# A change to a kernel

A Trainium2 kernel in raw Bass. Each change is traced through the code before it is run; then its result is given, and at the end why.

## The kernel

This version passes the check below. Parts that the changes do not touch are left out, as marked.

~~~python
import concourse.bass as bass
from concourse import mybir
from contextlib import ExitStack
F32 = mybir.dt.float32
F16 = mybir.dt.float16
BF16 = mybir.dt.bfloat16
I32 = mybir.dt.int32
U32 = mybir.dt.uint32
ALU = mybir.AluOpType
ACT = mybir.ActivationFunctionType
AX = mybir.AxisListType
P = 128
D = 128
BATCH, SEQ = 4, 1024
TOK = BATCH * SEQ
NT = TOK // P
CH = 512
NCH = TOK // CH
TPC = CH // P
DMA = 16
BLANK = 8
NOWHERE = 65536
ROW = D + 2
class Stage:
    def __init__(self, nc, name):
        self.nc, self.name, self.stack, self.sems = nc, name, ExitStack(), []
# ... lines 27 to 33 left out
    def sb(self, name, shape, dt=F32):
        return self.stack.enter_context(self.nc.sbuf_tensor(f"{self.name}_{name}", shape, dt))
    def ps(self, name, shape, dt=F32):
        return self.stack.enter_context(self.nc.psum_tensor(f"{self.name}_{name}", shape, dt))
    def sem(self, name):
        self.sems.append(self.nc.alloc_semaphore(f"{self.name}_{name}"))
        return self.sems[-1]
# ... lines 41 to 43 left out
    def __init__(self, eng, sem):
        self.eng, self.sem, self.n = eng, sem, 0
# ... lines 46 to 55 left out
        cleared, made = st.sem("cleared"), st.sem("made")
# ... lines 57 to 64 left out
def layernorm_stage(nc, ident, x_d, x, xn, xnT):
    NG = 4
# ... lines 67 to 71 left out
        loaded = [st.sem(f"loaded{g}") for g in range(NG)]
# ... lines 73 to 119 left out
def wide_attention_stage(nc, ident, xnT, w_q, w_k, w_v, o_d, sums_d, inv_d, max_d, w_d):
    HD = 64
    heads = P // HD
    groups = w_q.shape[1] // P
    KT = SEQ // P
    NC = SEQ // CH
# ... lines 126 to 135 left out
    PARTS = ((0, 0), (0, 1), (1, 0))
# ... lines 137 to 140 left out
    OUT_PARTS = {(1, 4): 0, (1, 5): 1, (1, 6): 2, (1, 7): 3}
# ... lines 142 to 144 left out
    BLK = 32
    BLOCKS = P // BLK
    assert w_q.shape[1] == SEQ and NC == 2 and heads == 2 and NI % 2 == 0 and UPC == NPROB
    with Stage(nc, "attn0") as st:
# ... lines 149 to 159 left out
        w_in = prob[:].rearrange("p n h q -> p (n h q)")[:, 0:3 * SEQ].rearrange("p (n e) -> p n e", n=3)
# ... lines 161 to 172 left out
        in_loaded, shift_in = ([st.sem(f"{n}{s}") for s in range(2)] for n in ("in_loaded", "shift_in"))
        shift_out = st.sem("shift_out")
# ... lines 175 to 183 left out
        def inputs():
            tokens = [(xnT[:, b * SEQ:(b + 1) * SEQ], [x[:, b * SEQ:(b + 1) * SEQ] for x in x_all], X_SCALE) for b in range(BATCH)]
            return tokens[:1] + [(w_in[:, n, :], [part[:, n, :] for part in w_all], W_SCALE) for n in range(3)] + tokens[1:]
# ... lines 187 to 254 left out
        def _(pool):
# ... lines 256 to 279 left out
            def normalise(i, slot, part):
# ... lines 281 to 283 left out
                width = NC * CH // len(OUT_PARTS)
# ... lines 285 to 291 left out
        def _(pe):
# ... lines 293 to 358 left out
            def body(i, slot, first, final):
                def beside(u):
# ... lines 361 to 463 left out
        def _(dve):
# ... lines 465 to 469 left out
            def merge(i, c):
                dve.wait_ge(maxed, U * i + (c + 1) * PER_HALF)
                tiles = slice(c * TPC, (c + 1) * TPC)
# ... lines 473 to 488 left out
            def body(i, slot, first, final):
                def beside(u):
# ... lines 491 to 514 left out
            for n, (src, parts, scale) in enumerate(inputs()):
                dve.wait_ge(all_hi, n + 1)
                V.scalar_tensor_tensor(out=parts[1], in0=src, scalar=scale, in1=parts[0], op0=ALU.mult, op1=ALU.subtract
# ... lines 518 to 520 left out
            dve.wait_ge(consts, 4)
            for m in range(U - LEAD):
                maximum(0, m)
                if m == PER_HALF - 1:
                    merge(0, 0)
                elif m == PER_HALF:
# ... lines 527 to 544 stand in the diff
    TILES = U * PAIR
    NPROB = 4 * HG
    RING = 3
# ... lines 548 to 550 left out
    BLK = 32
    BEHIND = 2
    LOOPS = (NI - 2) // 2
    SENDS = 2 * NT // NI
# ... lines 555 to 562 stand in the diff
        out = st.sb("out", [P, NQ, CH])
        job = beside(st)
# ... lines 565 to 577 stand in the diff
        def item_beside(i, slot, k):
            return (i + 1, 1 - slot, k - LEAD) if k >= LEAD else (i, slot, k - LEAD + U)
        def iterations(eng, body):
            body(0, 0, True, False)
            with eng.Fori(0, LOOPS) as j:
                body(2 * j + 1, 1, False, False)
                body(2 * j + 2, 0, False, False)
# ... lines 585 to 605 stand in the diff
                    sp.dma_start(max_d[slot, c].rearrange("a (j q) -> a j q", j=BLOCKS)[:, j, :],
                                 nmaxT[j * BLK:j * BLK + HG * TPC, c, :]).then_inc(shift_out, DMA)
                sp.wait_ge(shift_out, DMA * BLOCKS * (NQ * i + c + 1))
                for n in range(PAIR):
                    row = n * ROWS + STACK
                    sp.dma_start(qe[row:row + 1, slot, :, c * CH:(c + 1) * CH],
                                 max_d[slot, c].rearrange("(a m n t) q -> n a m (t q)", a=1, m=NP, n=PAIR)[n]).then_inc(shift_in[slot], DMA)
            def store(i, half):
                b, g = i // NG, i % NG
                sp.wait_ge(read_out, NQ * i + half + 1)
                for first, count, dst in ((0, R, o_d), (R, 1, l_d)):
                    for h in range(HG):
                        sp.dma_start(dst.rearrange("(g h r) t -> h g r t", h=HG, r=count)[
                                         h, bass.ds(g, 1), :, bass.ds(b * SEQ + half * CH, CH)].rearrange("a r t -> (a r) t"),
                                     out[h * COL + first:h * COL + first + count, half, :]).then_inc(stored[half], DMA)
            def body(i, slot, first, final, aside):
# ... lines 622 to 631 stand in the diff
                aside()
# ... lines 633 to 645 stand in the diff
                body(2 * j + 2, 0, False, False, lambda: job.clear(sp, j))
            body(NI - 1, 1, False, True, lambda: job.clear(sp, LOOPS))
            store(NI - 1, 1)
            for half in range(NQ):
# ... lines 650 to 656 stand in the diff
                nc.gpsimd.memset(out[:, half, 0:1], 0.0).then_inc(stored[half], 1)
            def hold(n):
                pool.wait_ge(scored, U * (n // SENDS) + LEAD + n % SENDS * (U - LEAD) // SENDS)
            job.run(pool, nc, hold)
        @block.tensor
        def _(pe):
            mm = nc.tensor.matmul
            def look(i, slot, m, first):
                c, pair, t, half = m // HALF_ITEMS, m // KT % NP, m // HALF_ITEMS * TPC + m % KT // 2, m % 2
                if m == 0:
                    pe.wait_ge(loaded[slot], DMA * LOADS * (i // 2 + 1))
# ... lines 668 to 674 left out
            def scores(i, slot, k, first):
                s, pair = divmod(k, NP)
                c, t = divmod(s, KT)
                if s % KT == 0 and pair == 0:
                    pe.wait_ge(shift_in[slot], DMA * SHIFTS * (NQ * (i // 2) + c + 1))
                if not (first and k < 1):
                    pe.wait_ge(exped, TILES * i + max(PAIR * k - RING + PAIR, 0))
# ... lines 682 to 686 left out
            def weigh(i, slot, w, first):
                s, p = divmod(w, NP)
                c, t = divmod(s, KT)
                if p == 0:
                    pe.wait_ge(exped, TILES * i + HG * (s + 1))
                if w == 0:
                    pe.wait_ge(v_loaded[slot], DMA * HG * (i // 2 + 1))
                if t == 0 and p == 0 and not (first and c == 0):
                    pe.wait_ge(read_out, NQ * i + c)
                cols = slice(p * COLS, (p + 1) * COLS)
# ... lines 697 to 716 left out
        def _(act):
            def read(i, half):
                act.wait_ge(weighed, U * i + (half + 1) * KT * NP)
                act.wait_ge(stored[half], 1 + DMA * STORES * i)
                nc.scalar.activation(out[:, half, :], acc[:], ACT.Copy).then_inc(read_out, 1)
            def body(i, slot, first, final):
                for k in range(U):
                    act.wait_ge(scored, U * i + k + 1)
                    if k % NP == 0 and not (first and PAIR * k < NPROB):
                        act.wait_ge(weighed, U * i + k + NP - NP * NPROB // HG)
# ... lines 727 to 736 left out
        def _(dve):
# ... lines 738 to 743 left out
            def merge(i, c, any_before):
                tiles = slice(c * TPC, (c + 1) * TPC)
# ... lines 746 to 749 left out
                if any_before:
                    dve.wait_ge(shift_out, DMA * BLOCKS * (NQ * (i - 1) + c + 1))
                V.transpose(nmaxT[:, c, :], nmax[:, c, :]).then_inc(max_ready, 1)
            def body(i, slot, first, final):
                for k in range(U):
# ... lines 755 to 757 left out
                    maximum(n, m)
                    if m == U - 1:
# ... lines 760 to 770 stand in the diff
                    merge(0, 0, False)
            iterations(dve, body)
def broadcast_rows(vec, n=P):
    return vec.partition_broadcast(n)
def output_projection(nc, name, o_d, sums_d, scale, w, bias, residual, s, beside=None):
    KH = o_d.shape[0] // P
    with Stage(nc, name) as st:
# ... lines 778 to 780 left out
        sums = st.sb("sums", [P, 2, KH, CH]) if sums_d is not None else None
# ... lines 782 to 784 left out
        consts, inverted, divided = (st.sem(n) for n in ("consts", "inverted", "divided"))
# ... lines 786 to 799 left out
        def _(sp):
            if job:
                job.load(sp)
            sp.dma_start(wt[:], w.rearrange("(k p) d -> p k d", p=P)).then_inc(consts, DMA)
            sp.dma_start(bias_b[:], broadcast_rows(bias)).then_inc(consts, DMA)
            def load(i, slot, first):
                if not first:
                    sp.wait_ge(projected, i - 1)
                sp.dma_start(o[:, slot, :, :], o_d.rearrange("(k p) t -> p k t", p=P)[:, :, bass.ds(i * CH, CH)]
                             ).then_inc(o_loaded[slot], DMA)
                if sums_d is not None:
                    sp.dma_start(sums[:, slot, :, :], sums_d.rearrange("(k p) t -> p k t", p=P)[:, :, bass.ds(i * CH, CH)]
                                 ).then_inc(o_loaded[slot], DMA)
# ... lines 813 to 854 left out
def project_and_route_stage(nc, ident, o_d, w, bias, s, xnT, router, router_bias, cT_d, beside, gated):
    KH = o_d.shape[0] // P
    E = 32
    PARTS = 3
    with Stage(nc, "out0") as st:
# ... lines 860 to 865 left out
        parts = st.sb("parts", [P, NT, PARTS, E], BF16)
# ... lines 867 to 870 left out
        before = st.sb("before", [P, 8, 8])
# ... lines 872 to 879 left out
        consts, projected, biased, summed = (st.sem(n) for n in ("consts", "projected", "biased", "summed"))
        o_loaded = [st.sem(f"o_loaded{n}") for n in range(2)]
        names = ("router_in", "made", "table_stored", "w_turned", "w_ready", "logits", "route_step", "scored", "parts_ready", "b_turned", "b_copied")
        (router_in, made, stored, w_turned, w_ready, logits, route_step, scored, parts_ready, b_turned, b_copied) = (st.sem(n) for n in names)
# ... lines 884 to 947 left out
        def _(dve):
# ... lines 949 to 999 left out
            def weights():
# ... lines 1001 to 1044 left out
def combine_stage(nc, name, ident, x, s, s_norm, f_d, f_turned, f_norm, x_out, xn_d, xnT):
    NG = 4
# ... lines 1047 to 1051 left out
    with Stage(nc, name) as st:
# ... lines 1053 to 1060 left out
        consts, dve_step, f_tp = st.sem("consts"), st.sem("dve_step"), st.sem("f_tp")
        loaded = [st.sem(f"loaded{g}") for g in range(NG)]
# ... lines 1063 to 1065 left out
        turned, evacuated, stored = (st.sem(n) for n in ("turned", "evacuated", "stored"))
# ... lines 1067 to 1231 left out
    LOADS = 6
    def __init__(self, ctx, nc, weights):
        self.HT = 17
        self.weights = weights
        self.raw = ctx.enter_context(nc.sbuf_tensor("gated_raw", [P, 3, self.HT, P], F32))
    def load(self, sp, loaded):
        w_gate, w_up, w_down, sh_gate, sh_up, sh_down = self.weights
        for n, (src, sh) in enumerate(((w_gate, sh_gate), (w_up, sh_up), (w_down, sh_down))):
            own = self.raw[:, n, 0:self.HT - 1, :]
            if n < 2:
                sp.dma_start(own, src.rearrange("(k e) i h -> (e i) k h", e=2)).then_inc(loaded, DMA)
            else:
                sp.dma_start(own.rearrange("h k (e i) -> h (k e) i", e=2), src.rearrange("e h i -> h e i")).then_inc(loaded, DMA)
            sp.dma_start(self.raw[:, n, self.HT - 1, :], sh).then_inc(loaded, DMA)
def gated_experts_stage(nc, ident, xnT, cT_d, gated, fT):
    E = 32
    HT = 17
# ... lines 1249 to 1251 left out
    PARTS = ((0, 0), (0, 1), (1, 0))
# ... lines 1253 to 1434 left out
class ExpertWeights:
    LOADS = 1
    def __init__(self, ctx, nc, name, weights_d):
        self.weights_d = weights_d
        E, _, F = weights_d[0].shape
        self.w2 = ctx.enter_context(nc.sbuf_tensor(f"{name}_w2", [P, E * F], F32))
    def load(self, sp, loaded):
        w2_d = self.weights_d[2]
        sp.dma_start(self.w2[:].rearrange("p (k d) -> p k d", d=D), w2_d.rearrange("e (k p) d -> p (e k) d", p=P)).then_inc(loaded, DMA)
# ... lines 1444 to 1448 left out
class RowScatter:
    def __init__(self, st, held, send_d, share_d, xs_d, weights, blank_d=None):
        self.held, self.send_d, self.share_d, self.xs_d, self.weights, self.blank_d = held, send_d, share_d, xs_d, weights, blank_d
        self.share = st.sb("share", [P, 2, NT])
        self.send = st.sb("send", [P, 2, NT], I32)
        self.rows = st.sb("sent_rows", [P, NT, ROW])
        self.loaded, self.sent, self.weights_in = st.sem("send_loaded"), st.sem("sent"), st.sem("weights_in")
        self.copied, self.numbered = st.sem("rows_copied"), st.sem("numbered")
        if blank_d is not None:
            self.blank, self.blank_made, self.blanked = st.sb("blank", [P, BLANK * D]), st.sem("blank_made"), st.sem("blanked")
            self.experts, self.clears = weights.weights_d[0].shape[0], blank_d.shape[0] // (P * BLANK)
    def load(self, sp):
        sp.dma_start(self.send[:], self.send_d[:]).then_inc(self.loaded, DMA)
        sp.dma_start(self.share[:], self.share_d[:]).then_inc(self.loaded, DMA)
# ... lines 1463 to 1493 left out
class DividedProjection:
    AT = 4
    ROUNDS = NT // AT
    def __init__(self, st, nc, o_d, sums_d, inv_d, scale, w, bias, s):
        self.nc, self.o_d, self.sums_d, self.inv_d, self.scale, self.w, self.bias, self.s = nc, o_d, sums_d, inv_d, scale, w, bias, s
        self.heads = sums_d.shape[0]
        assert TOK == P // self.heads * CH
        self.o, self.inv, self.sums = st.sb("attn_o", [P, TOK]), st.sb("attn_inv", [P, NCH, CH]), st.sb("attn_sums", [P, CH])
        self.wt, self.bias_b = st.sb("attn_wt", [P, D]), st.sb("attn_bias", [P, D])
        self.w_in, self.sums_in, self.inv_out, self.o_in, self.inverted, self.scaled, self.divided, self.projected, self.summed = (
            st.sem(n) for n in ("w_in", "sums_in", "inv_out", "o_in", "inverted", "scaled", "divided", "proj_done", "proj_summed"))
        self.inv_in = [st.sem(f"inv_in{n}") for n in range(NCH)]
    def pieces(self, a):
        return a.rearrange("h (n t) -> (h n) t", n=P // self.heads)
    def tiles(self, r):
        return range(r * self.AT, (r + 1) * self.AT)
    def load(self, sp):
        sp.dma_start(self.sums[:], self.pieces(self.sums_d)).then_inc(self.sums_in, DMA)
        sp.dma_start(self.wt[:], self.w).then_inc(self.w_in, DMA)
        sp.dma_start(self.bias_b[:], broadcast_rows(self.bias)).then_inc(self.w_in, DMA)
        sp.dma_start(self.o[:], self.o_d[:]).then_inc(self.o_in, DMA)
# ... lines 1515 to 1522 left out
        V = self.nc.vector
# ... lines 1524 to 1546 left out
def sorted_experts_stage(nc, name, ident, blocks, xs_d, expert_d, weights, y_d, beside=None):
# ... lines 1548 to 1550 left out
    UNROLL = 4
    NL = blocks // UNROLL
    assert blocks % UNROLL == 0 and NL >= 3
    with Stage(nc, name) as st:
# ... lines 1555 to 1568 left out
        (consts, x_turned, x_copied, projected, gelu_done, summed, b2_ready, y_ready, b1_turned, b1_ready) = (st.sem(n) for n in names)
        stored, kept = st.sem("stored"), st.sem("kept")
        loaded, w1_in = ([st.sem(f"{n}{u}") for u in range(UNROLL)] for n in ("loaded", "w1_in"))
# ... lines 1572 to 1625 left out
        def _(pool):
# ... lines 1627 to 1629 left out
            def send(n):
# ... lines 1631 to 1687 left out
        def _(act):
# ... lines 1689 to 1693 left out
            def body(n, u, first, final):
# ... lines 1695 to 1699 left out
                for k in range(FT):
                    own = slice(k * P, (k + 1) * P)
                    nc.scalar.activation(hidT[:, s, own], up[:, s, own], ACT.Gelu, bias=b1[:, bass.ds(e * FT + k, 1)]).then_inc(gelu_done, 1)
# ... lines 1703 to 1709 left out
        def _(dve):
            V = nc.vector
            def finish(n, s):
# ... lines 1713 to 1715 left out
                V.tensor_scalar(b2_share[:, s, :], b2[:, bass.ds(e * D, D)], share, None, ALU.mult).then_inc(b2_ready, 1)
# ... lines 1717 to 1737 left out
                iterations(dve, with_division, attention)
            else:
                iterations(dve, body)
# ... lines 1741 to 1758 stand in the diff
        four = [P, NT, E, E]
        score, shifted, mask, hot, weight, rank, place, place2 = (
            st.sb(n, full) for n in ("score", "shifted", "mask", "hot", "weight", "rank", "place", "place2"))
        pair, pair2 = st.sb("pair", four), st.sb("pair2", four)
        before = st.sb("before", [P, E, E])
        earlier, ones = st.sb("earlier", [P, P]), st.sb("ones", [P, P])
        red = st.sb("red", [P, NT])
        count, room, start, end = (st.sb(n, [P, E]) for n in ("count", "room", "start", "end"))
        begun = st.sb("begun", [P, E, NT])
        spread = st.sb("spread", [P, E, E])
        slot, wsel = st.sb("slot", [P, 2, NT]), st.sb("wsel", [P, 2, NT])
        send_i = st.sb("send_i", [P, 2, NT], I32)
        first_i, first = st.sb("first_i", [P, blocks], I32), st.sb("first", [P, blocks])
        past, owner, owner_i = st.sb("past", [1, blocks, E]), st.sb("owner", [1, blocks]), st.sb("owner_i", [1, blocks], I32)
        ps = st.ps("ps", [P, SLOTS, CH])
        lg = st.ps("lg", [P, NT, E])
        ranked, tallied = st.ps("ranked", [P, 2, NT, E]), st.ps("tallied", [P, 2, NT, E])
        names = ("w_in", "consts", "filled", "high", "rested", "middle", "low", "v_ready", "stored")
        w_in, consts, filled, high, rested, middle, low, v_ready, stored = (st.sem(n) for n in names)
        names = ("router_in", "built", "zero_made", "zeroed", "logits", "shifted_ready", "exped", "route_step", "mask_ready", "counted",
                 "maps_ready", "maps_stored")
# ... lines 1780 to 1785 stand in the diff
            for j in range(2):
                sp.dma_start(b_col[:, j:j + 1], column(b_qkv[j * D:(j + 1) * D])).then_inc(consts, DMA)
            sp.dma_start(bv_b[:], broadcast_rows(b_qkv[2 * D:3 * D])).then_inc(consts, DMA)
            sp.dma_start(wr[:], w).then_inc(router_in, DMA)
            sp.dma_start(bias_b[:], broadcast_rows(bias)).then_inc(router_in, DMA)
# ... lines 1791 to 1811 stand in the diff
            pool.wait_ge(zero_made, 1)
            nc.gpsimd.iota(zero[:, :, D:D + 1].bitcast(I32), [[0, blocks // NZ], [0, 1]], base=NOWHERE, channel_multiplier=0
                           ).then_inc(zero_made, 1)
            nc.gpsimd.memset(before[:], 1.0).then_inc(built, 1)
            nc.gpsimd.memset(earlier[:], 1.0).then_inc(built, 1)
            nc.gpsimd.memset(ones[:], 1.0).then_inc(built, 1)
            nc.gpsimd.iota(first_i[:], [[P, blocks]], base=0, channel_multiplier=0).then_inc(built, 1)
            pool.wait_ge(built, 4)
            nc.gpsimd.affine_select(out=before[:], in_=before[:], compare_op=ALU.is_ge, fill=0.0, base=-1,
# ... lines 1821 to 1826 stand in the diff
            pool.wait_ge(maps_stored, 3 * DMA)
        @block.tensor
        def _(pe):
            mm = nc.tensor.matmul
            def fill(n):
                c, j = divmod(n, 3)
                if n >= SLOTS:
                    c_old, j_old = divmod(n - SLOTS, 3)
                    if j_old < 2:
                        pe.wait_ge(high, 2 * c_old + j_old + 1)
                        pe.wait_ge(rested, 2 * c_old + j_old + 1)
                    else:
                        pe.wait_ge(v_ready, c_old + 1)
                if j < 2:
                    last = mm(ps[:, n % SLOTS, :], wq[:, j * D:(j + 1) * D], xnT[:, c * CH:(c + 1) * CH], start=True, stop=True)
                else:
                    for t in range(TPC):
                        last = mm(ps[:, n % SLOTS, t * P:(t + 1) * P], xnT[:, (c * TPC + t) * P:(c * TPC + t + 1) * P],
                                  wq[:, 2 * D:3 * D], start=True, stop=True)
                last.then_inc(filled, 1)
# ... lines 1847 to 1851 left out
            def count():
                pe.wait_ge(built, 6)
# ... lines 1854 to 1857 left out
            pe.wait_ge(w_in, DMA)
            for n in range(3):
                fill(n)
            pe.wait_ge(router_in, 2 * DMA)
            for h in range(4):
                score_tiles(h)
                fill(3 + h)
            for n in range(7, N):
                if n == 14:
                    count()
                fill(n)
        @block.scalar
        def _(act):
# ... lines 1871 to 1882 stand in the diff
                if m + 1 < 2 * NCH:
                    first_part(m + 1)
# ... lines 1885 to 1889 left out
        def _(dve):
# ... lines 1891 to 1897 left out
            def remainder(m):
                c, j = divmod(m, 2)
                dve.wait_ge(high, m + 1)
# ... lines 1901 to 1915 stand in the diff
                dve.wait_ge(logits, 1)
                link(V.tensor_tensor(score[:], lg[:], per_expert(bias_b), ALU.add))
                link(V.reduce_max(red[:], score[:], AX.X))
                V.tensor_tensor(shifted[:], score[:], per_tok(red), ALU.subtract).then_inc(shifted_ready, 1)
            def softmax():
                dve.wait_ge(built, 6)
# ... lines 1922 to 1936 left out
            def weights():
# ... lines 1938 to 2012 left out
class SsmPowers:
    LOG = SEQ.bit_length() - 1
    KEPT = 5
    def __init__(self, st, A_r, A_i, B_r, B_i, C_r, C_i, kept_d):
        self.vecs, self.kept_d = (A_r, A_i, B_r, B_i, C_r, C_i), kept_d
        self.par, self.cols = st.sb("par", [P, 6]), st.sb("cols", [P, 13])
        self.turns, self.turn_tmp = st.sb("turns", [P, 3, self.LOG]), st.sb("turn_tmp", [P, 3])
        self.kept = st.sb("kept", [P, self.KEPT, SEQ])
        self.tmp, self.tmp2 = st.sb("tmp", [P, SEQ]), st.sb("tmp2", [P, SEQ])
        self.par_in, self.step, self.squared, self.rooted, self.finished, self.stored = (
            st.sem(n) for n in ("par_in", "step", "squared", "rooted", "finished", "stored"))
        self.based, self.turn_step, self.turned, self.doubled = (st.sem(n) for n in ("based", "turn_step", "turned", "doubled"))
    def load(self, sp):
        for n, vec in enumerate(self.vecs):
            sp.dma_start(self.par[:, n:n + 1], column(vec)).then_inc(self.par_in, DMA)
# ... lines 2028 to 2038 left out
        self.dve, self.V, self.link = dve, nc.vector, Chain(dve, self.step)
        V, link = self.V, self.link
# ... lines 2041 to 2083 left out
    def to_unit(self, done=None):
# ... lines 2085 to 2089 left out
        last = self.V.tensor_tensor(self.sn, self.sn, self.t, ALU.mult)
# ... lines 2091 to 2119 left out
        V, link, n = self.V, self.link, 1 << k
# ... lines 2121 to 2125 left out
        link(V.scalar_tensor_tensor(out=Er[:, n:2 * n], in0=Ei[:, 0:n], scalar=nsn, in1=tmp[:, 0:n], op0=ALU.mult, op1=ALU.add))
        last = V.scalar_tensor_tensor(out=Ei[:, n:2 * n], in0=Er[:, 0:n], scalar=sn, in1=tmp2[:, 0:n], op0=ALU.mult, op1=ALU.add)
# ... lines 2128 to 2133 left out
        V, link, tmp, tmp2 = self.V, self.link, self.tmp, self.tmp2
        Er, Ei, Wr, Wi = (self.kept[:, n, :] for n in range(4))
        link(V.tensor_scalar(tmp[:], Er, self.wr, None, ALU.mult))
        link(V.scalar_tensor_tensor(out=Wr, in0=Ei, scalar=self.nwi, in1=tmp[:], op0=ALU.mult, op1=ALU.add))
        link(V.tensor_scalar(tmp2[:], Ei, self.wr, None, ALU.mult))
        V.scalar_tensor_tensor(out=Wi, in0=Er, scalar=self.wi, in1=tmp2[:], op0=ALU.mult, op1=ALU.add).then_inc(self.finished, 1)
def combine_and_send_stage(nc, ident, x, s, f_d, f_norm, xnT, w, bias, blocks, xs_d, expert_d, weights, powers_d, skip):
    NG = 4
# ... lines 2142 to 2148 left out
    with Stage(nc, "mix1") as st:
# ... lines 2150 to 2160 left out
        before = st.sb("before", [P, E, E])
# ... lines 2162 to 2166 left out
        slot, kept_pick = st.sb("slot", [P, 2, GT]), st.sb("kept_pick", [P, 2, GT])
        send = st.sb("send", [P, 2, NT], I32)
        owner = st.sb("owner", [1, E, blocks // E], I32)
# ... lines 2170 to 2175 left out
        loaded = [st.sem(f"loaded{g}") for g in range(NG)]
# ... lines 2177 to 2182 left out
        (made, zero_made, zeroed, owner_made, owner_stored, logits, shifted_ready, exped, mask_ready, counted, maps_ready, sent, weights_in) = (
            st.sem(n) for n in names)
# ... lines 2185 to 2477 left out
    LOADS = 13
    def __init__(self, ctx, nc, index_b, index_t, sg_w, sg_b, eg_w, eg_b, exp_bias, ew1, eb1, ew2, eb2, ew3, eb3, ln_g, ln_b):
        sb = lambda n, shape, dt=F32: ctx.enter_context(nc.sbuf_tensor(f"chosen_{n}", shape, dt))
        self.M, E, H = index_b.shape[0] // P, 8, 64
        M, F, FT = self.M, E * H, E * H // P
        self.index_b, self.index_t = index_b, index_t
        self.ib, self.it, self.row = (sb(n, [P, M], I32) for n in ("ib", "it", "row"))
        self.fb, self.ft, self.neg = (sb(n, [P, M]) for n in ("fb", "ft", "neg"))
        self.x = sb("x", [P, M, D])
        self.raw = sb("raw", [P, 3, FT, P])
        self.gr, self.gbias, self.xbias = sb("gr", [E + 1, D]), sb("gbias", [1, E + 1]), sb("xbias", [P, E])
        self.b12, self.b3 = sb("b12", [1, 2, F]), sb("b3", [E, D])
        self.gamma, self.beta = sb("gamma", [P, H]), sb("beta", [P, H])
        one = lambda v: v.rearrange("(a n) -> a n", a=1)
        self.pairs = ((self.raw[:, 0, :, :], ew1.rearrange("(k e) h d -> (e h) k d", e=2)),
                      (self.raw[:, 1, :, :], ew2.rearrange("(k e) h d -> (e h) k d", e=2)),
                      (self.raw[:, 2, :, :].rearrange("d k (e h) -> d (k e) h", e=2), ew3.rearrange("e d h -> d e h")),
                      (self.gr[0:E, :], eg_w), (self.gr[E:E + 1, :], sg_w), (self.gbias[:, 0:E], one(eg_b)), (self.gbias[:, E:E + 1], one(sg_b)),
                      (self.xbias[:], broadcast_rows(exp_bias)), (self.b12[:, 0, :], one(eb1.rearrange("e h -> (e h)"))),
                      (self.b12[:, 1, :], one(eb2.rearrange("e h -> (e h)"))), (self.b3[:], eb3),
                      (self.gamma[:], broadcast_rows(ln_g)), (self.beta[:], broadcast_rows(ln_b)))
    def load(self, sp, index_in, inputs_in):
        for m in range(self.M):
            for dst, src in ((self.ib, self.index_b), (self.it, self.index_t)):
                sp.dma_start(dst[:, m:m + 1], column(src[m * P:(m + 1) * P])).then_inc(index_in, DMA)
        for dst, src in self.pairs:
            sp.dma_start(dst, src).then_inc(inputs_in, DMA)
# ... lines 2505 to 2509 left out
        link(V.scalar_tensor_tensor(out=self.fb[:], in0=self.fb[:], scalar=float(SEQ), in1=self.ft[:], op0=ALU.mult, op1=ALU.add))
        V.tensor_copy(self.row[:], self.fb[:]).then_inc(row_ready, 1)
    def at(self, m):
        return bass.IndirectOffsetOnAxis(ap=self.row[:, m:m + 1].bitcast(U32), axis=0)
def linear_and_shared_stage(nc, ident, xnT, Wq, bq, Wk, bk, Wv, bv, Wg, bg, Wo, bo, s, sw1, sb1, sw2, sb2, sw3, sb3, ln_g, ln_b, f_d, chosen, xn_d):
    DH = 256
    HALF = DH // P
# ... lines 2517 to 2520 left out
    with Stage(nc, "linattn") as st:
        wq, wk, wg, wo = st.sb("wq", [P, DH]), st.sb("wk", [P, DH]), st.sb("wg", [P, DH]), st.sb("wo", [P, HALF, D])
        wkv = st.sb("wkv", [P, 2 * DH])
        b_col = st.sb("b_col", [P, 2, HALF])
# ... lines 2525 to 2549 left out
        late = st.ps("late", [P, TPC, P])
# ... lines 2551 to 2565 left out
            def load(ready, *pairs):
                for dst, src in pairs:
                    sp.dma_start(dst, src).then_inc(ready, DMA)
# ... lines 2569 to 2711 left out
        def _(act):
            def take_qk(n, p, base):
                act.wait_ge(filled, base + p + 1)
                nc.scalar.activation(qkT[:, n % 2, p // 2, p % 2, :], piece[:, p % 2, :], ACT.Identity,
                                     bias=b_col[:, p // 2, p % 2:p % 2 + 1]).then_inc(emptied, 1)
# ... lines 2717 to 2725 left out
            def copy_group(g):
                act.wait_ge(z_turned, g + 1)
                nc.scalar.activation(zT[0:H, :], late[0:H, :, :].rearrange("h t p -> h (t p)"), ACT.Identity, scale=affine[:, 0:1],
                                     bias=affine[:, 1:2]).then_inc(z_copied, 1)
# ... lines 2730 to 2871 left out
        before = st.sb("before", [P, E, E])
# ... lines 2873 to 3015 left out
def recurrent_block_kernel(nc, a, out):
    def scratch(name, shape, dt=F32):
        return nc.dram_tensor(name, shape, dt).ap()
    def inputs(prefix, names):
        return [a[prefix + n] for n in names.split()]
# ... lines 3021 to 3023 left out
    BLOCKS = 2 * TOK // P + 8
    sorted_x, picked = scratch("sorted_x", [BLOCKS * P, ROW]), [scratch(f"picked{n}", [2 * TOK, D]) for n in range(2)]
    send = scratch("send", [P, 2, NT], I32)
    pick_weight, owner = scratch("pick_weight", [P, 2, NT]), scratch("owner", [1, BLOCKS], I32)
    with ExitStack() as ctx:
        ident = ctx.enter_context(nc.sbuf_tensor("identity", [P, P], F32))
        xnT = ctx.enter_context(nc.sbuf_tensor("xnT", [P, TOK], F32))
        x, s = (ctx.enter_context(nc.sbuf_tensor(n, [P, NT, D], F32)) for n in ("x", "s"))
        make_identity(nc, ident)
        def sorted_experts(layer, blocks, weights, beside=None):
            sorted_experts_stage(nc, f"experts{layer}", ident, blocks, sorted_x[0:blocks * P, :], owner[:, 0:blocks], weights,
                                 picked[layer - 1], beside)
        layernorm_stage(nc, ident, a["L0_attn_x"].rearrange("b t d -> (b t) d"), x, s, xnT)
        o0 = scratch("o0", [8, P, TOK])
        wide_attention_stage(nc, ident, xnT, *inputs("L0_attn_", "w_q w_k w_v"), o0, scratch("sums0", [2, 4, CH]),
                             scratch("inv0", [2, 4, CH]), scratch("max0", [2, 2, 8, P], BF16), scratch("w0", [2, P, 3, SEQ], F16))
        powers = scratch("powers", [P, SsmPowers.KEPT, SEQ])
        with ExitStack() as held:
            gated = GatedInputs(held, nc, inputs("L0_ffn_", "w_gate w_up w_down sh_gate sh_up sh_down"))
            project_and_route_stage(nc, ident, o0.rearrange("g r t -> (g r) t"), a["L0_attn_w_proj"], a["L0_attn_b_proj"], s, xnT,
                                    a["L0_ffn_gate_w"], a["L0_ffn_gate_bias"], cT,
                                    lambda st: SsmPowers(st, *inputs("L2_attn_", "A_real A_imag B_real B_imag C_real C_imag"), powers), gated)
            fT = held.enter_context(nc.sbuf_tensor("fT", [P, TOK], F32))
            gated_experts_stage(nc, ident, xnT, cT, gated, fT)
# ... lines 3048 to 3059 stand in the diff
        ROOM = 5 * TOK // 4 // P
        with ExitStack() as held:
            weights = ExpertWeights(held, nc, "experts2", inputs("L2_ffn_", "w1 b1 w2 b2"))
            combine_and_send_stage(nc, ident, x, s, picked[0], (a["L1_ffn_gamma"], a["L1_ffn_beta"], 1e-5), xnT,
                                   *inputs("L2_ffn_", "w_router b_router"), ROOM, sorted_x[0:ROOM * P, :], owner[:, 0:ROOM], weights, powers,
                                   a["L2_attn_D"])
            sorted_experts(2, ROOM, weights)
        combine_stage(nc, "mix2", ident, x, s, None, picked[1], False, None, None, xn, xnT)
        with ExitStack() as held:
            chosen = RoutedInputs(held, nc, *inputs(
# ... lines 3070 to 3088 left out
~~~

## The check

Each version is built for the chip and then run in the instruction-level simulator with its race detector on. The run must end, and the outputs must be finite and agree with the reference within bounds. A version can fail by a data race, a semaphore race, a deadlock, NaN or inf, wrong values, a read of memory that it has not written, or a refusal by the build. The simulator fills memory that was never written with NaN and refuses most reads of bytes that still belong to an earlier tile.

## Change 1, to the kernel above

~~~diff
--- before.py
+++ after.py
@@ -527,18 +527,49 @@
                     turn(0, 0, False)
             iterations(dve, body)
             invert(NI - 1)
-def narrow_attention_stage(nc, ident, q_d, k_d, v_d, o_d, l_d, max_d, beside):
-    HEADS, R = 16, 8
-    HG = 4
-    PAIR = 2
-    NP = HG // PAIR
-    COL = P // HG
-    NG = HEADS // HG
+class NarrowInputs:
+    HEADS, R, HG, PAIR = 16, 8, 4, 2
+    NP, COL, NG, ROWS = HG // PAIR, P // HG, HEADS // HG, P // PAIR
     Q_PARTS, K_PARTS = (0, 0, 1, 1, 0, 2), (0, 1, 0, 1, 2, 0)
-    STACK = len(Q_PARTS) * R
-    ROWS = P // PAIR
+    KT = SEQ // P
+    LOADS = 2 * len(Q_PARTS) * PAIR
+    FIRST_STORES = 2 * 3 + NG
+    STORES = FIRST_STORES
+    def __init__(self, ctx, nc, q_d, k_d, v_d):
+        self.nc, self.q_d, self.k_d, self.v_d = nc, q_d, k_d, v_d
+        sb = lambda name, shape, dt: ctx.enter_context(nc.sbuf_tensor(f"narrow_{name}", shape, dt))
+        self.qe, self.ke = (sb(n, [P, 2, self.NP, SEQ], BF16) for n in ("qe", "ke"))
+        self.v = sb("v", [P, 2, self.KT, self.HG, self.COL], F32)
+        self.late, self.late_v = [sb(f"late{n}", [P, 2, SEQ], BF16) for n in range(3)], sb("late_v", [P, self.KT, D], F32)
+        sem = lambda name: nc.alloc_semaphore(f"narrow_{name}")
+        self.loaded, self.v_loaded = ([sem(f"{n}{s}") for s in range(2)] for n in ("loaded", "v_loaded"))
+        self.filled, self.first_stored, self.stored = sem("filled"), sem("first_stored"), sem("inputs_stored")
+        self.sems = [*self.loaded, *self.v_loaded, self.filled, self.first_stored, self.stored]
+    def fill(self, pool):
+        for n in range(self.PAIR):
+            row = n * self.ROWS + self.ROWS // 2
+            self.nc.gpsimd.memset(self.ke[row:row + self.ROWS // 2, :, :, :], 1.0).then_inc(self.filled, 1)
+            pool.wait_ge(self.filled, n + 1)
+        self.nc.gpsimd.memset(self.v[:], 1.0).then_inc(self.filled, 1)
+    def load(self, sp, i, slot):
+        b, g, count = i // self.NG, i % self.NG, self.HG * self.R
+        for dst, src, order in ((self.qe, self.q_d, self.Q_PARTS), (self.ke, self.k_d, self.K_PARTS)):
+            for blk, part in enumerate(order):
+                parts = src[part][bass.ds(g * count, count), bass.ds(b * SEQ, SEQ)].rearrange("(m n r) t -> n r m t", n=self.PAIR, r=self.R)
+                for n in range(self.PAIR):
+                    row = n * self.ROWS + blk * self.R
+                    sp.dma_start(dst[row:row + self.R, slot, :, :], parts[n]).then_inc(self.loaded[slot], DMA)
+    def load_v(self, sp, i, slot):
+        b, g = i // self.NG, i % self.NG
+        for h in range(self.HG):
+            sp.dma_start(self.v[:, slot, :, h, 0:self.R],
+                         self.v_d[bass.ds(g, 1), bass.ds(b * SEQ, SEQ), h * self.R:(h + 1) * self.R].rearrange("a (t p) e -> p (a t) e", p=P)
+                         ).then_inc(self.v_loaded[slot], DMA)
+def narrow_attention_stage(nc, inputs, o_d, l_d, max_d, beside):
+    R, HG, PAIR, NP, COL, NG, KT = (inputs.R, inputs.HG, inputs.PAIR, inputs.NP, inputs.COL, inputs.NG, inputs.KT)
+    STACK = len(inputs.Q_PARTS) * R
+    ROWS = inputs.ROWS
     NI = BATCH * NG
-    KT = SEQ // P
     NQ = SEQ // CH
     STEPS = NQ * KT
     U = STEPS * NP
@@ -555,8 +586,8 @@
     COLS = CH // NP
     assert LOOPS + 1 == 8 and NI % 2 == 0 and NP == 2 and NQ == 2 and TILES % NPROB == 0 and HG * TPC <= BLK
     with Stage(nc, "attn1") as st:
-        qe, ke = st.sb("qe", [P, 2, NP, SEQ], BF16), st.sb("ke", [P, 2, NP, SEQ], BF16)
-        v = st.sb("v", [P, 2, KT, HG, COL])
+        qe, ke, v, loaded, v_loaded, LOADS = inputs.qe, inputs.ke, inputs.v, inputs.loaded, inputs.v_loaded, inputs.LOADS
+        st.sems.extend(inputs.sems)
         prob = st.sb("prob", [P, NPROB, CH])
         half_max = st.sb("half_max", [P, 2, HG, KT])
         nmax, nmaxT = st.sb("nmax", [P, NQ, BLK], BF16), st.sb("nmaxT", [P, NQ, BLK], BF16)
@@ -565,13 +596,12 @@
         peek = st.ps("peek", [P, NPEEK, PAIR, CH])
         score = st.ps("score", [P, RING, CH])
         acc = st.ps("acc", [P, CH])
-        loaded, v_loaded, shift_in = ([st.sem(f"{n}{s}") for s in range(2)] for n in ("loaded", "v_loaded", "shift_in"))
-        shift_out, cleared, ones_made = st.sem("shift_out"), st.sem("cleared"), st.sem("ones_made")
+        shift_in = [st.sem(f"shift_in{s}") for s in range(2)]
+        shift_out, cleared = st.sem("shift_out"), st.sem("cleared")
         stored = [st.sem(f"stored{half}") for half in range(NQ)]
         peeked, maxed, merged, max_ready, scored, exped, weighed, read_out = (
             st.sem(n) for n in ("peeked", "maxed", "merged", "max_ready", "scored", "exped", "weighed", "read_out"))
         block = st.block()
-        LOADS = 2 * len(Q_PARTS) * PAIR
         SHIFTS = PAIR
         STORES = 2 * HG
         BLOCKS = P // BLK
@@ -585,21 +615,6 @@
             body(NI - 1, 1, False, True)
         @block.sync
         def _(sp):
-            def load(i, slot, first=False):
-                b, g = i // NG, i % NG
-                for dst, src, order in ((qe, q_d, Q_PARTS), (ke, k_d, K_PARTS)):
-                    if first and dst is ke:
-                        sp.wait_ge(ones_made, 2 * PAIR)
-                    for blk, part in enumerate(order):
-                        parts = src[part][bass.ds(g * HG * R, HG * R), bass.ds(b * SEQ, SEQ)].rearrange("(m n r) t -> n r m t", n=PAIR, r=R)
-                        for n in range(PAIR):
-                            sp.dma_start(dst[n * ROWS + blk * R:n * ROWS + (blk + 1) * R, slot, :, :], parts[n]).then_inc(loaded[slot], DMA)
-            def load_v(i, slot):
-                b, g = i // NG, i % NG
-                for h in range(HG):
-                    sp.dma_start(v[:, slot, :, h, 0:R],
-                                 v_d[bass.ds(g, 1), bass.ds(b * SEQ, SEQ), h * R:(h + 1) * R].rearrange("a (t p) e -> p (a t) e", p=P)
-                                 ).then_inc(v_loaded[slot], DMA)
             def shift(i, slot, c):
                 sp.wait_ge(max_ready, NQ * i + c + 1)
                 for j in range(BLOCKS):
@@ -622,10 +637,10 @@
                 if not final:
                     if not first:
                         sp.wait_ge(scored, U * i)
-                    load(i + 1, 1 - slot)
+                    inputs.load(sp, i + 1, 1 - slot)
                     if not first:
                         sp.wait_ge(weighed, U * i)
-                    load_v(i + 1, 1 - slot)
+                    inputs.load_v(sp, i + 1, 1 - slot)
                 shift(i, slot, 1)
                 if not first:
                     store(i - 1, 1)
@@ -633,13 +648,11 @@
                 store(i, 0)
                 if not final:
                     shift(i + 1, 1 - slot, 0)
-            load(0, 0, True)
-            sp.wait_ge(cleared, 1)
-            load_v(0, 0)
-            sp.wait_ge(cleared, 3)
+            sp.wait_ge(cleared, 2)
             job.load(sp)
             shift(0, 0, 0)
             sp.wait_ge(job.blank_made, 1)
+            sp.wait_ge(inputs.stored, DMA * inputs.STORES)
             body(0, 0, True, False, lambda: job.load_expert(sp, LOOPS))
             with sp.Fori(0, LOOPS) as j:
                 body(2 * j + 1, 1, False, False, lambda: job.load_expert(sp, j))
@@ -650,7 +663,6 @@
                 sp.wait_ge(stored[half], 1 + DMA * STORES * NI)
         @block.gpsimd
         def _(pool):
-            nc.gpsimd.memset(v[:], 1.0).then_inc(cleared, 1)
             for c in range(NQ):
                 nc.gpsimd.memset(nmax[:, c, :], 0.0).then_inc(cleared, 1)
             for half in range(NQ):
@@ -760,11 +772,7 @@
                         merge(n, 1, not first)
                     elif m == HALF_ITEMS - 1:
                         merge(n, 0, True)
-            for n in range(PAIR):
-                for slot in range(2):
-                    row = n * ROWS + ROWS // 2
-                    V.memset(ke[row:row + ROWS // 2, slot, :, :], 1.0).then_inc(ones_made, 1)
-            dve.wait_ge(cleared, 3)
+            dve.wait_ge(cleared, 2)
             for m in range(U - LEAD):
                 maximum(0, m)
                 if m == HALF_ITEMS - 1:
@@ -1741,18 +1749,19 @@
             finish(blocks - 1, 1)
 def column(vec):
     return vec.rearrange("(p a) -> p a", a=1)
-def dispatch_and_project_stage(nc, xnT, w, bias, blocks, xs_d, send_d, weight_d, expert_d, w_qkv, b_qkv, q_d, k_d, v_d):
+def dispatch_and_project_stage(nc, xnT, w, bias, blocks, xs_d, send_d, weight_d, expert_d, w_qkv, b_qkv, later):
     HEADS, HD, GROUP = 16, 8, 4
     CPB = SEQ // CH
     N = 3 * NCH
     SLOTS = 4
     E = 8
     NZ = 4
+    q_d, k_d, v_d = later.q_d, later.k_d, later.v_d
     with Stage(nc, "proj1") as st:
         wq, b_col, bv_b = st.sb("wq", [P, 3 * D]), st.sb("b_col", [P, 2]), st.sb("bv_b", [P, D])
         rest = st.sb("rest", [P, 2, CH])
-        part = [st.sb(f"part{n}", [P, 2, TOK], BF16) for n in range(3)]
-        v = st.sb("v", [P, NT, D])
+        EARLY = TOK - SEQ
+        parts, early_v = [st.sb(f"part{n}", [P, 2, EARLY], BF16) for n in range(3)], st.sb("v", [P, EARLY // P, D])
         zero = st.sb("zero", [P, blocks // NZ, ROW])
         wr, bias_b = st.sb("wr", [P, E]), st.sb("bias_b", [P, E])
         full = [P, NT, E]
@@ -1780,6 +1789,11 @@
         (router_in, built, zero_made, zeroed, logits, shifted_ready, exped, route_step, mask_ready, counted, maps_ready, maps_stored) = (
             st.sem(n) for n in names)
         block = st.block()
+        def part(n, j, start, width):
+            return parts[n][:, j, start:start + width] if start < EARLY else later.late[n][:, j, start - EARLY:start - EARLY + width]
+        def values_of(start, width):
+            tiles = slice(start % EARLY // P, (start % EARLY + width) // P)
+            return early_v[:, tiles, :] if start < EARLY else later.late_v[:, tiles, :]
         @block.sync
         def _(sp):
             sp.dma_start(wq[:], w_qkv).then_inc(w_in, DMA)
@@ -1791,21 +1805,24 @@
             sp.wait_ge(zero_made, 2)
             for n in range(NZ):
                 sp.dma_start(xs_d.rearrange("(n p r) d -> n p (r d)", n=NZ, p=P)[n], zero[:].rearrange("p r d -> p (r d)")).then_inc(zeroed, DMA)
-            n = 0
             for b in range(BATCH):
+                done = {0: later.first_stored, BATCH - 1: later.stored}.get(b, stored)
                 cols = slice(b * SEQ, (b + 1) * SEQ)
                 for j, dst in enumerate((q_d, k_d)):
                     sp.wait_ge(low, 2 * CPB * (b + 1) - 1 + j)
                     for which in range(3):
-                        sp.dma_start(dst[which][:, cols], part[which][:, j, cols]).then_inc(stored, DMA)
-                        n += 1
+                        sp.dma_start(dst[which][:, cols], part(which, j, b * SEQ, SEQ)).then_inc(done, DMA)
                 sp.wait_ge(v_ready, CPB * (b + 1))
                 for g in range(HEADS // GROUP):
                     sp.dma_start(v_d[g, cols, :].rearrange("(t p) e -> p t e", p=P),
-                                 v[:, b * SEQ // P:(b + 1) * SEQ // P, g * GROUP * HD:(g + 1) * GROUP * HD]).then_inc(stored, DMA)
-                    n += 1
+                                 values_of(b * SEQ, SEQ)[:, :, g * GROUP * HD:(g + 1) * GROUP * HD]).then_inc(done, DMA)
+                if b == 1:
+                    sp.wait_ge(later.first_stored, DMA * later.FIRST_STORES)
+                    sp.wait_ge(later.filled, later.PAIR + 1)
+                    later.load(sp, 0, 0)
+                    later.load_v(sp, 0, 0)
             sp.wait_ge(zeroed, NZ * DMA)
-            sp.wait_ge(stored, DMA * n)
+            sp.wait_ge(stored, DMA * (BATCH - 2) * later.STORES)
         @block.gpsimd
         def _(pool):
             nc.gpsimd.memset(zero[:], 0.0).then_inc(zero_made, 1)
@@ -1821,6 +1838,8 @@
                                     pattern=[[1, E], [-1, E]], channel_multiplier=0).then_inc(built, 1)
             nc.gpsimd.affine_select(out=earlier[:], in_=earlier[:], compare_op=ALU.is_ge, fill=0.0, base=-1,
                                     pattern=[[1, P]], channel_multiplier=-1).then_inc(built, 1)
+            pool.wait_ge(built, 6)
+            later.fill(pool)
             for n, (dst, src) in enumerate(((send_d, send_i), (weight_d, wsel), (expert_d, owner_i))):
                 pool.wait_ge(maps_ready, n + 1)
                 pool.dma_start(dst[:], src[:]).then_inc(maps_stored, DMA)
@@ -1871,12 +1890,12 @@
             def first_part(m):
                 c, j = divmod(m, 2)
                 act.wait_ge(filled, 3 * c + j + 1)
-                nc.scalar.activation(part[0][:, j, c * CH:(c + 1) * CH], ps[:, (3 * c + j) % SLOTS, :], ACT.Identity, bias=b_col[:, j:j + 1]
+                nc.scalar.activation(part(0, j, c * CH, CH), ps[:, (3 * c + j) % SLOTS, :], ACT.Identity, bias=b_col[:, j:j + 1]
                                      ).then_inc(high, 1)
             def second_part(m):
                 c, j = divmod(m, 2)
                 act.wait_ge(rested, m + 1)
-                nc.scalar.activation(part[1][:, j, c * CH:(c + 1) * CH], rest[:, j, :], ACT.Copy).then_inc(middle, 1)
+                nc.scalar.activation(part(1, j, c * CH, CH), rest[:, j, :], ACT.Copy).then_inc(middle, 1)
             act.wait_ge(consts, 3 * DMA)
             first_part(0)
             for m in range(2 * NCH):
@@ -1901,15 +1920,14 @@
                 if m >= 2:
                     dve.wait_ge(low, m - 1)
                 V.scalar_tensor_tensor(out=rest[:, j, :], in0=ps[:, (3 * c + j) % SLOTS, :], scalar=b_col[:, j:j + 1],
-                                       in1=part[0][:, j, c * CH:(c + 1) * CH], op0=ALU.add, op1=ALU.subtract).then_inc(rested, 1)
+                                       in1=part(0, j, c * CH, CH), op0=ALU.add, op1=ALU.subtract).then_inc(rested, 1)
             def third_part(m):
                 c, j = divmod(m, 2)
-                cols = slice(c * CH, (c + 1) * CH)
                 dve.wait_ge(middle, m + 1)
-                V.tensor_tensor(part[2][:, j, cols], rest[:, j, :], part[1][:, j, cols], ALU.subtract).then_inc(low, 1)
+                V.tensor_tensor(part(2, j, c * CH, CH), rest[:, j, :], part(1, j, c * CH, CH), ALU.subtract).then_inc(low, 1)
             def values(c):
                 dve.wait_ge(filled, 3 * c + 3)
-                V.tensor_tensor(v[:, c * TPC:(c + 1) * TPC, :], ps[:, (3 * c + 2) % SLOTS, :].rearrange("p (t e) -> p t e", t=TPC),
+                V.tensor_tensor(values_of(c * CH, CH), ps[:, (3 * c + 2) % SLOTS, :].rearrange("p (t e) -> p t e", t=TPC),
                                 bv_b[:].unsqueeze(1).to_broadcast([P, TPC, D]), ALU.add).then_inc(v_ready, 1)
             def scores():
                 dve.wait_ge(router_in, 2 * DMA)
@@ -3048,12 +3066,14 @@
             combine_stage(nc, "mix0", ident, x, s, (a["L0_attn_ln_gamma"], a["L0_attn_ln_beta"], 1e-6), fT, True, None, None, None, xnT)
         q1, k1 = scratch("q1", [3, P, TOK], BF16), scratch("k1", [3, P, TOK], BF16)
         v1, o1, sums1 = scratch("v1", [4, TOK, 32]), scratch("o1", [P, TOK]), scratch("sums1", [16, TOK])
-        dispatch_and_project_stage(nc, xnT, *inputs("L1_ffn_", "Wg bg"), BLOCKS, sorted_x, send, pick_weight, owner,
-                                   a["L1_attn_W_qkv"], a["L1_attn_b_qkv"], q1, k1, v1)
         with ExitStack() as held:
             weights = ExpertWeights(held, nc, "experts1", inputs("L1_ffn_", "W1 b1 W2 b2"))
-            narrow_attention_stage(nc, ident, q1, k1, v1, o1, sums1, scratch("max1", [2, 2, 16, P], BF16),
-                                   lambda st: RowScatter(st, s, send, pick_weight, sorted_x, weights, picked[1]))
+            with ExitStack() as narrow:
+                first = NarrowInputs(narrow, nc, q1, k1, v1)
+                dispatch_and_project_stage(nc, xnT, *inputs("L1_ffn_", "Wg bg"), BLOCKS, sorted_x, send, pick_weight, owner,
+                                           a["L1_attn_W_qkv"], a["L1_attn_b_qkv"], first)
+                narrow_attention_stage(nc, first, o1, sums1, scratch("max1", [2, 2, 16, P], BF16),
+                                       lambda st: RowScatter(st, s, send, pick_weight, sorted_x, weights, picked[1]))
             inv1 = scratch("inv1", [16, TOK])
             sorted_experts(1, BLOCKS, weights, lambda st: DividedProjection(st, nc, o1, sums1, inv1, D ** -0.5, a["L1_attn_W_out"],
                                                                             a["L1_attn_b_out"], s))
~~~

### Trace

1. Hunks in order.
- `NarrowInputs` is new. It allocates `qe`, `ke`, `v`, three `late` and `late_v`, plus semaphores `loaded`, `v_loaded`, `filled`, `first_stored` and `inputs_stored`. It holds `fill`, `load` and `load_v`.
- `narrow_attention_stage` takes `inputs`, adopts its tensors, and extends `st.sems`. `ones_made` is gone.
- Its sync block drops the first loads, waits `cleared` 2, and waits `inputs.stored` before the body.
- Its pool block drops the `v` memset. Its Vector block drops the `ke` memsets and waits `cleared` 2.
- `dispatch_and_project_stage` splits parts and values at `EARLY` = 3072. It splits the store semaphores and issues `load(0,0)` and `load_v(0,0)` at b == 1.
- Its pool block calls `later.fill`. The activation, Vector and DMA operands go through `part()` and `values_of()`.
- The kernel body allocates `ExpertWeights` and `NarrowInputs` ahead of proj1.

2. Constants. NP = 2, COL = 32, NG = 4, ROWS = 64, LOADS = 2*6*2 = 24, FIRST_STORES = 6 + 4 = 10 and STORES = 10. One batch in proj1 issues 2*3 part stores and HEADS//GROUP = 4 value stores, so 10 matches. The names used in class scope are plain expressions, and the comprehensions in `__init__` use locals.

3. Store semaphores. b = 0 puts 160 on `first_stored`, and the wait is `DMA * later.FIRST_STORES` = 160. b = 1 and 2 put 320 on `stored`, and the final wait is 16*2*10 = 320. b = 3 puts 160 on `inputs_stored`, waited for in the narrow stage as `DMA * inputs.STORES` = 160. Each wait asks for the full total, so no partial mix of increments can satisfy one. That agrees with the Trainium skill's DMA page: only the full count means landed.

4. Does any load read q1, k1 or v1 too early? `load(0,0)` reads columns 0..1023, written at b = 0 and covered by `first_stored` 160. Items 1 to 3 also read batch 0. Items 4 to 11 read batches 1 and 2, finished by sync's wait before proj1 ends. Items 12 to 15 read batch 3, and `sp.wait_ge(inputs.stored, ...)` stands before `body(0, ...)`, which issues the first load of the stage. The b = 2 and b = 3 stores running beside `load(0,0)` write columns from 2048 up, and the b = 1 stores write 1024..2047. All are disjoint from the bytes read.

5. Ones in `ke` and `v`. The memsets cover rows 32..63 and 96..127 over both slots. Loads overwrite rows up to n*64+47, leaving row 48 at one as before. Starts at 32 and 96 with 32 partitions match the partitions the Vector memsets used, and GpSimd may write SBUF. `filled` climbs 1, 2, 3, and sync waits for `later.PAIR + 1` = 3 before both loads. Slot 1 is loaded later by the same sync engine, after that wait. TensorE reads after `loaded` and `v_loaded`, whose increments follow it. So the removed `ones_made` wait and the removed wait `cleared` 1 both have a successor.

6. Could sync and pool block each other in proj1? Sync at b == 1 needs `filled` 3. Pool reaches `fill` after `built` 6. Four increments come from three memsets and an iota, and two from the affine selects, all on pool. None waits on sync's b loop. The maps wait comes after `fill`. `low` and `v_ready` come from Vector, fed by TensorE and ScalarE; Vector and TensorE need `built` 6, but none of the three needs `later.filled`. No cycle appears in the printed lines.

7. Ranges of `part()`. Chunk 5 starts at 2560 and ends at 3072 inside `parts`. Chunk 6 starts at 3072, giving `late[:, j, 0:512]`, and chunk 7 gives 512:1024. The b = 3 store takes 0:1024. For `values_of`, start 2560 gives tiles 20..24 of 24. Start 3072 gives 0..4 and 3584 gives 4..8 of `late_v`. The b = 2 store takes 16..24 and the b = 3 store 0..8. No slice straddles the split.

8. Lifetime of the late buffers. The b = 3 stores may still read `late` and `late_v` after proj1 closes. Those tensors belong to the `narrow` stack, which closes after the narrow stage, and sync has waited for the stores by then. The loads in flight write `qe`, `ke` and `v` slot 0, also on that stack. The order of the closes protects both.

9. `cleared` in the narrow stage. Two `nmax` memsets give 2, and sync and Vector wait for 2. `stored[half]` keeps its memset increment of 1. `loaded[0]` gets 384 in proj1, and the wait for i = 0 is 16*24*1 = 384. Item 2 brings 768, with the wait at 16*24*2. Item 14 brings 3072, with factor 8. `v_loaded[0]` starts at 64, and the wait is 16*4 = 64.

10. Is slot reuse still safe? `inputs.load(sp, i + 1, 1 - slot)` keeps `scored, U * i`, and `load_v` keeps `weighed, U * i`. For i = 0 the target is slot 1, unread so far. The shift writes row n*64+48 of `qe`, outside every load's rows.

11. Semaphore clearing. The new semaphores join `st.sems` before `st.block()`. The body of `Stage` is left out. If its clear comes at exit, counts from proj1 survive until used. Nothing printed shows a clear at entry, and proj1's own list does not contain them.

12. Space in proj1, bytes per partition.
- Persistent: 512 + 16384 + 32768 = 49664.
- `NarrowInputs`: 3*8192 + 12288 + 4096 = 40960.
- Stage: weights and biases 2056, `rest` 4096, `parts` 36864, `early_v` 12288, `zero` 18*130*4 = 9360, `wr` and `bias_b` 64, eight `full` 8192, two `four` 16384. `before` to `send_i` comes to 3584, `first_i` and `first` 576, `past` 2304, owners 576. Sum 96344.
- Together 186968.
`w2` adds 8*F*4, and F is not printed. With F = 512 it is 16384, giving 203352 against about 208 KiB, so about 9,500 remain. With F = 1024 the total would be 219736 and would not fit. F = 512 is the plausible size beside D = 128, but no printed line fixes it.

13. Space in the narrow stage grows by 16384 for the late buffers. `prob`, `out` and the `RowScatter` tensors are modest, and that stage lacks proj1's 96 KB.

14. Dropped names. `ident`, `HEADS`, `q_d` and `part[...]` have no remaining use in the printed lines of either stage. The left-out lines are not visible.

15. Weighing. No fault follows from the printed code. The riskiest new access is the early `load(0,0)` reading q1, k1 and v1 and overwriting ones in `ke` and `v`. It is closed by `sp.wait_ge(later.first_stored, DMA * later.FIRST_STORES)` and `sp.wait_ge(later.filled, later.PAIR + 1)`. The residual risks are F in the space total and the unseen clear in `Stage`. The forecast is a pass.

Verdict before the run: it passes the check (chance of passing: 82 in 100).

### Result

The version passed the check. It also gave the right result on a Trainium2 chip.

## Why change 1 passed

A near version failed with a data race:

~~~text
RaceCondition: Single-core race (core 0)
WRITE(attn1_nmax) without proper synchronization with prior op READ(proj1_part1) that updates narrow_inputs_stored to 80, but this WRITE only waited on narrow_inputs_stored >= 0 since its last clear or decrement (269 increments before that are not counted). The prior op is SDMA packets on HWDGE queue of SP (qSPDynamicHW) engines 0,1,2,3,4,5,6,7,8,9,10,11,12,13,14,15 (#866 on engine 0).
[cut]
~~~

From that version to this one (the hunks that bear on the fault; 2 others are left out):

~~~diff
--- before.py
+++ after.py
@@ -535,5 +535,5 @@
     LOADS = 2 * len(Q_PARTS) * PAIR
     FIRST_STORES = 2 * 3 + NG
-    STORES = (BATCH - 1) * FIRST_STORES
+    STORES = FIRST_STORES
     def __init__(self, ctx, nc, q_d, k_d, v_d):
         self.nc, self.q_d, self.k_d, self.v_d = nc, q_d, k_d, v_d
@@ -541,4 +541,5 @@
         self.qe, self.ke = (sb(n, [P, 2, self.NP, SEQ], BF16) for n in ("qe", "ke"))
         self.v = sb("v", [P, 2, self.KT, self.HG, self.COL], F32)
+        self.late, self.late_v = [sb(f"late{n}", [P, 2, SEQ], BF16) for n in range(3)], sb("late_v", [P, self.KT, D], F32)
         sem = lambda name: nc.alloc_semaphore(f"narrow_{name}")
         self.loaded, self.v_loaded = ([sem(f"{n}{s}") for s in range(2)] for n in ("loaded", "v_loaded"))
@@ -1760,6 +1761,6 @@
         wq, b_col, bv_b = st.sb("wq", [P, 3 * D]), st.sb("b_col", [P, 2]), st.sb("bv_b", [P, D])
         rest = st.sb("rest", [P, 2, CH])
-        part = [st.sb(f"part{n}", [P, 2, TOK], BF16) for n in range(3)]
-        v = st.sb("v", [P, NT, D])
+        EARLY = TOK - SEQ
+        parts, early_v = [st.sb(f"part{n}", [P, 2, EARLY], BF16) for n in range(3)], st.sb("v", [P, EARLY // P, D])
         zero = st.sb("zero", [P, blocks // NZ, ROW])
         wr, bias_b = st.sb("wr", [P, E]), st.sb("bias_b", [P, E])
@@ -1782,6 +1783,6 @@
         lg = st.ps("lg", [P, NT, E])
         ranked, tallied = st.ps("ranked", [P, 2, NT, E]), st.ps("tallied", [P, 2, NT, E])
-        names = ("w_in", "consts", "filled", "high", "rested", "middle", "low", "v_ready")
-        w_in, consts, filled, high, rested, middle, low, v_ready = (st.sem(n) for n in names)
+        names = ("w_in", "consts", "filled", "high", "rested", "middle", "low", "v_ready", "stored")
+        w_in, consts, filled, high, rested, middle, low, v_ready, stored = (st.sem(n) for n in names)
         names = ("router_in", "built", "zero_made", "zeroed", "logits", "shifted_ready", "exped", "route_step", "mask_ready", "counted",
                  "maps_ready", "maps_stored")
@@ -1789,4 +1790,9 @@
             st.sem(n) for n in names)
         block = st.block()
+        def part(n, j, start, width):
+            return parts[n][:, j, start:start + width] if start < EARLY else later.late[n][:, j, start - EARLY:start - EARLY + width]
+        def values_of(start, width):
+            tiles = slice(start % EARLY // P, (start % EARLY + width) // P)
+            return early_v[:, tiles, :] if start < EARLY else later.late_v[:, tiles, :]
         @block.sync
         def _(sp):
@@ -1801,14 +1807,14 @@
                 sp.dma_start(xs_d.rearrange("(n p r) d -> n p (r d)", n=NZ, p=P)[n], zero[:].rearrange("p r d -> p (r d)")).then_inc(zeroed, DMA)
             for b in range(BATCH):
-                stored = later.stored if b else later.first_stored
+                done = {0: later.first_stored, BATCH - 1: later.stored}.get(b, stored)
                 cols = slice(b * SEQ, (b + 1) * SEQ)
                 for j, dst in enumerate((q_d, k_d)):
                     sp.wait_ge(low, 2 * CPB * (b + 1) - 1 + j)
                     for which in range(3):
-                        sp.dma_start(dst[which][:, cols], part[which][:, j, cols]).then_inc(stored, DMA)
+                        sp.dma_start(dst[which][:, cols], part(which, j, b * SEQ, SEQ)).then_inc(done, DMA)
                 sp.wait_ge(v_ready, CPB * (b + 1))
                 for g in range(HEADS // GROUP):
                     sp.dma_start(v_d[g, cols, :].rearrange("(t p) e -> p t e", p=P),
-                                 v[:, b * SEQ // P:(b + 1) * SEQ // P, g * GROUP * HD:(g + 1) * GROUP * HD]).then_inc(stored, DMA)
+                                 values_of(b * SEQ, SEQ)[:, :, g * GROUP * HD:(g + 1) * GROUP * HD]).then_inc(done, DMA)
                 if b == 1:
                     sp.wait_ge(later.first_stored, DMA * later.FIRST_STORES)
@@ -1817,4 +1823,5 @@
                     later.load_v(sp, 0, 0)
             sp.wait_ge(zeroed, NZ * DMA)
+            sp.wait_ge(stored, DMA * (BATCH - 2) * later.STORES)
         @block.gpsimd
         def _(pool):
~~~

The split leaves b = 3's stores unwaited when proj1 closes, so the easiest break is a store still reading SBUF that attn1 gives to a new tensor. Two things prevent it. `sp.wait_ge(stored, DMA * (BATCH - 2) * later.STORES)` = 16*2*10 = 320 ends the stores of b = 1 and 2, which read `parts` and `early_v`; b = 0's were awaited through `first_stored` at 160. b = 3's stores read `later.late` and `later.late_v`, allocated on the `narrow` stack, which outlives attn1. Sync also waits for `inputs.stored` at 160 before `body(0, ...)`.

The near version kept all batches in proj1's own `part` and `v`, put b = 1 to 3 on `narrow_inputs_stored`, and left proj1 without waiting for them. The count 80 in the message is likely the fifth store of b = 1, the k store of part 1: 5*16. The message does not name the engine that wrote `nmax`; likely it is Pool, whose attn1 memset of `nmax` waits on nothing of that semaphore, which fits ">= 0". Since the detector pairs this write with the read of `proj1_part1`, `nmax` lies on freed bytes of that tensor.

The rule, from the message and the code: compute of another engine may rewrite a freed buffer only after a wait covers the sync DMA reading it. The Trainium skill adds that only a DMA's full completion count shows its data has landed.

The trace in hindsight. The forecast was right. Step 8 decided it, with step 3's 320: the late buffers outlive proj1 and the early stores are awaited. Step 14 is false: it says `HEADS` and `q_d` "have no remaining use in the printed lines of either stage". The dispatch stage still has `range(HEADS // GROUP)` and `enumerate((q_d, k_d))`; both names are defined there, so nothing breaks. Step 11 rested on the left-out body of `Stage`, and step 12 guessed F = 512. The pass settles that the space suffices and that no clear spoils the counts carried from proj1; F itself stays unprinted.

To carry over. When a change lets DMAs outlive the stage that issued them, check for each that its source buffer lives until the wait that covers it, since another engine in the next stage may write those bytes without that wait.
